# A change to a kernel

A Trainium2 kernel in raw Bass. Each change is traced through the code before it is run; then its result is given, and at the end why.

## The inputs

The reference program's inputs, by name, type and shape:

~~~text
x: float32 [6250, 256]
src: int32 [100000]
dst: int32 [100000]
L0_gnn_W: float32 [256, 256]
L0_gnn_bias: float32 [256]
L0_mix_Wqkv: float32 [256, 768]
L0_mix_Wproj: float32 [256, 256]
L0_mix_bproj: float32 [256]
L0_mix_ln_g: float32 [256]
L0_mix_ln_b: float32 [256]
L0_mix_Wg1: float32 [256, 64]
L0_mix_bg1: float32 [64]
L0_mix_Wg2: float32 [64, 256]
L0_mix_bg2: float32 [256]
L0_ffn_attention_mask: float32 [8, 1, 1, 512]
L0_ffn_wr: float32 [256, 1]
L0_ffn_br: float32 [1]
L0_ffn_w1: float32 [256, 1024]
L0_ffn_b1: float32 [1024]
L0_ffn_w2: float32 [1024, 256]
L0_ffn_b2: float32 [256]
~~~

## The kernel

This version passes the check below. Parts that the changes do not touch are left out, as marked.

~~~python
import itertools
import struct
from contextlib import ExitStack, contextmanager
import concourse.bass as bass
from concourse import mybir
F32 = mybir.dt.float32
BF16 = mybir.dt.bfloat16
F16 = mybir.dt.float16
I32 = mybir.dt.int32
ALU = mybir.AluOpType
ACT = mybir.ActivationFunctionType
AX = mybir.AxisListType
NODES, C, EDGES = 6250, 256, 100000
P = 125
NW = NODES // P
NPAIR = NW // 2
EP, EC = 125, EDGES // 125
GH = C // 4
HID = 4 * C
HC = HID // 128
KEEP = NODES // 2 - 1
EPS = 1e-5
TILE = 128
COLS = 1024
LOGF = 10
NB = 34
GROUP = 2
GEDGE = GROUP * TILE
ROUND = NB // GROUP
HOTS = 8
NOH = HOTS * GROUP
NBLK = (EDGES + GEDGE - 1) // GEDGE
NROUND = NBLK // ROUND
assert NROUND * ROUND == NBLK
LAG = 2
NXR = 4
MERGE_DOWN_TO = {4: 3, 5: 4, 6: 6, 7: 8}
HCH = 200
NHIST = EC // HCH
RUN = 4
COLBITS, ROWBITS = 13, 7
NOROW, NOWIN, BASE = 127, 63, 0x20000000
EMPTY = struct.unpack("<f", struct.pack("<I", BASE | NOWIN << COLBITS + ROWBITS | NOROW << COLBITS))[0]
PART = 2 * C
NEWTON = 3
TOP = 15
NPARTS = 3
DIGIT = 3
LEVELS = (1 << DIGIT) - 1
SUM_PARTS = 5
SUM_OF = NW // SUM_PARTS
LOW = 17
COARSE = 6
STEPS = 3, 6
SEARCH = sum(STEPS)
IDX_PARTS = ((0, 4), (4, 8), (8, 12), (12, ROUND))
NB_KT = 2
PEEK_FROM, PEEK, PEEK_LEAD = 16, 11, -17
KMAX_AT = PEEK * (NPAIR - 1 - PEEK_FROM) - PEEK_LEAD + 8
HELD = 24
HIST_AT = (3, 13, 23)
WSS_AT = 2
KEYS_AT = 34
FIRST_ROWS = (NB + 7) // 8
MAINS_FIRST = (3, 7)
LEADS = (2, 12, 15, 20, 33)
XCH = 10
NXL = NW // XCH
EARLY = 768
KT_BANK = (4, 5)
EARLY_LOG = 8
SPRAY = 112
SPILL = 4
def gps_layer(nc, x, src, dst, W, bias, Wqkv, Wproj, bproj, ln_g, ln_b, Wg1, bg1, Wg2, bg2,
              wr, br, w1, b1, w2, b2, out):
    table = nc.dram_tensor("table", (NODES, PART), F16, kind="Internal").ap()
    ctx = ExitStack()
    with ctx:
        def sb(name, shape, dt=F32):
            return ctx.enter_context(nc.sbuf_tensor(name, shape, dt))
        def sem(name):
            return ctx.enter_context(nc.semaphore(name))
        bank = [ctx.enter_context(nc.psum_tensor(f"bank{i}", [128, 512], F32)) for i in range(8)]
# ... lines 84 to 129 left out
        WT = sb("WT", [128, 2, C])
# ... lines 131 to 154 left out
        deg = sb("deg", [P, NW])
        norm = sb("norm", [P, NW])
        nwt = sb("nwt", [P, 3, NW])
# ... lines 158 to 178 left out
        row_f = lnb_wide[0:1, :, :].rearrange("p a c -> p (a c)")
        ones_b = sb("ones_b", [128, 128], BF16)
        rows_b = sb("rows_b", [65, C], BF16)
        rows_h = sb("rows_h", [65, C], BF16)
        row_part = Wg1_in[0:1, :, :].rearrange("p a c -> p (a c)").bitcast(BF16)
# ... lines 184 to 196 left out
        xb = W_in[0:P, 0, :]
        xm = keyA[0:P, 0 * C:1 * C]
        wz1 = sb("wz1", [P, 1])
        agg = WT[0:P, 0, :]
        low = WT[0:P, 1, :]
        x1 = keyA[0:P, 1 * C:2 * C]
        z = keyA[0:P, 2 * C:3 * C]
        zw = keyA[0:P, 3 * C:4 * C]
        zT = vv_all[:, :, :].rearrange("p a n -> p (a n)")[:, 0:2 * P].rearrange("p (c n) -> p c n", c=2)
# ... lines 206 to 208 left out
        wz = sb("wz", [P, NW])
        spent = spent_all[0:P, :]
        sel_i = spent[:, 0:NW].bitcast(I32)
        sel_m = spent[:, NW:2 * NW].bitcast(I32)
        half_k = spent[:, 2 * NW:4 * NW].rearrange("p (a w) -> p a w", a=2)
        mask = spent[:, 4 * NW:7 * NW].rearrange("p (a w) -> p a w", a=3)
        scr = spent[:, 11 * NW:(11 + LEVELS) * NW].bitcast(BF16)[:, 0:LEVELS * NW].rearrange("p (a w) -> p a w", a=LEVELS)
        level_sums = nwt[:, 2, 0:LEVELS]
        gsum = sb("gsum", [P, 1])
        eqsum = sb("eqsum", [P, 1])
        thr = sb("thr", [P, 2])
        want = sb("want", [P, 2])
        tmp1 = nwt[:, 0, 0:LEVELS]
        above = nwt[:, 1, 0:LEVELS + 1]
        coef = spent[:, 10 * NW:11 * NW]
        names = ("edges wload wmain const const2 wtp wev hotr hist stats normd rowsh wss wsc diag nwt bn bna bg1 kps cntp chain sortd "
                 "keyp tabs final issued outs xn tp hid main hgv gtp ghT gps gate hev split xstore "
                 "moved kT kmaxd cntd kmt kmx kmr kv ekv xnr ctxp sumcp sumtp sumtc vdone ctxn wqcp wqcd oh arrived visits freed due duerow selfused "
                 "op og pp xb xm sum xh low x1 st nt zed ge zwt ztp zT hp gelu yp yv base halves csum").split()
        s = {n: sem("s_" + n) for n in names}
        s_slot = [sem(f"s_slot{j}") for j in range(NB)]
        s_xr = [sem(f"s_xr{j}") for j in range(NXR)]
        s_hself = [sem(f"s_hself{j}") for j in range(2)]
        s_xt = [sem(f"s_xt{j}") for j in range(2)]
        s_tab = [sem(f"s_tab{j}") for j in range(NPARTS)]
        s_idx = [sem(f"s_idx{j}") for j in range(len(IDX_PARTS))]
        s_x = [sem(f"s_in{j}") for j in range(NXL)]
        def tab_landed(m, n):
            return 32 * len(range(n, m, NPARTS))
        block = ctx.enter_context(nc.Block())
        src_v = src.rearrange("(p j) -> p j", p=EP)
        dst_v = dst.rearrange("(p j) -> p j", p=EP)
        held = [of[:, :, :].rearrange("p a c -> p (a c)") for of in (w1_sb, w2_sb)] + [behind_hot_win]
        def turned_x(m, ahead=1):
            n = ahead * 2 * P
            if m < HELD:
                flat = held[m // 8][:, m % 8 * 2 * P:m % 8 * 2 * P + n]
                return flat.rearrange("p (w c n) -> p w c n", w=ahead, c=2)
            return xnT[:, m:m + ahead, :, :]
# ... lines 248 to 252 left out
        def at_head(eng, first, end):
            return nc.Fori(first, end, engines=(eng.engine,), head_slot={eng.engine: 0})
        @contextmanager
        def counted(eng, name, first, end):
            count = eng.alloc_register(name)
            eng.reg_mov(count, first)
            nc.br(name + "_loop", engines=(eng.engine,))
            with nc.body(name + "_loop", valid_engines=(eng.engine,)):
                q = eng.snap(count, min_val=0, max_val=NBLK - 1)
                eng.reg_add(count, count, 1)
                yield q, count
                eng.br_lt(count, end, on_true=name + "_loop", on_false=name + "_end")
            nc.switch_bb(name + "_end")
        @block.sync
        def _(sp):
# ... lines 268 to 283 left out
            for to, of in late:
                sp.dma_start(to, of).then_inc(s["wload"], 16)
            with nc.allow_non_contiguous_dma(reason="a short vector onto partitions"):
                sp.dma_start(b1_sb[:, :], b1.rearrange("(c p) -> p c", p=128)).then_inc(s["wload"], 16)
# ... lines 288 to 299 left out
            def table_rows(m):
                n = m % NPARTS
                sp.wait_ge(s["split"], m + 1)
                for lo, hi in row_parts:
                    sp.dma_start(tab_v[lo:hi, m, :], parts[lo:hi, n, :, :].rearrange("p a c -> p (a c)")).then_inc(s_tab[n], 16)
# ... lines 305 to 308 left out
            def indices(i, part):
                lo, hi = IDX_PARTS[part]
                sp.dma_start(idx_stage[:, lo * GROUP:hi * GROUP],
                             col_of[:, bass.ds(i * NB + lo * GROUP, (hi - lo) * GROUP)]).then_inc(s_idx[part], 16)
            def landed(i, k):
                for j in range(k * GROUP, (k + 1) * GROUP):
                    sp.wait_ge(s_slot[j], i * 16 + 16)
                sp.sem_inc(s["arrived"], 1)
                due = sp.value_load(due_row[0:1, bass.ds(i * ROUND + k, 1)], min_val=1, max_val=NBLK + 2 * NW + HOTS)
                sp.wait_ge(s["visits"], due)
                sp.sem_inc(s["freed"], 1)
# ... lines 320 to 335 left out
        def _(g):
            g.iota(iota_i[:, :], pattern=[[1, 128]], base=0, channel_multiplier=0).then_inc(s["const"], 1)
            g.iota(part_i[:, :], pattern=[[0, 1]], base=0, channel_multiplier=1).then_inc(s["const"], 1)
            g.memset(ident[:, :], 0.0).then_inc(s["const"], 1)
            g.memset(ones[:, :], 1.0).then_inc(s["const"], 1)
            g.memset(zeros[:, :], 0.0).then_inc(s["const"], 1)
            g.memset(vv_all[:, :, C:C + 1], 1.0).then_inc(s["const"], 1)
            g.wait_ge(s["const"], 6)
            g.affine_select(out=ident[:, :], in_=ident[:, :], compare_op=ALU.not_equal, fill=1.0, base=0,
                            pattern=[[-1, 128]], channel_multiplier=1).then_inc(s["const2"], 1)
            g.affine_select(out=lower[:, :], in_=ones[:, 0:128], compare_op=ALU.is_gt, fill=0.0, base=0,
                            pattern=[[1, 128]], channel_multiplier=-1).then_inc(s["const2"], 1)
            g.affine_select(out=heads[:, :], in_=ones[:, 0:128], compare_op=ALU.is_ge, fill=0.0, base=0,
                            pattern=[[-32, 4], [0, 32]], channel_multiplier=1).then_inc(s["const2"], 1)
            g.wait_ge(s["const2"], 3)
            g.affine_select(out=heads[:, :], in_=heads[:, :], compare_op=ALU.is_ge, fill=0.0, base=31,
                            pattern=[[32, 4], [0, 32]], channel_multiplier=-1).then_inc(s["const2"], 1)
            g.tensor_copy(ident_b[:, :], ident[:, :]).then_inc(s["const2"], 1)
            g.wait_ge(s["const2"], 5)
            g.wait_ge(s["wsc"], 1)
            for o in range(2):
                g.tensor_scalar(diag[:, o, :], ident[:, :], wun[:, o:o + 1], None, ALU.mult).then_inc(s["diag"], 1)
                g.tensor_scalar(diag[:, 2 + o, :], ident[:, :], b_col[:, o:o + 1], None, ALU.mult).then_inc(s["diag"], 1)
            for m in range(NW):
                j, n = m % 2, m % NPARTS
                g.wait_ge(s["hev"], m + 1)
                g.tensor_tensor(parts[:, n, 1, :], h_s[:, j, :], parts[:, n, 0, :], ALU.subtract).then_inc(s["split"], 1)
            for n in range(NPARTS):
                g.wait_ge(s_tab[n], tab_landed(NW, n))
            g.wait_ge(s["tabs"], 1)
            with at_head(nc.gpsimd, 0, NROUND) as i:
                for part, (lo, hi) in enumerate(IDX_PARTS):
                    g.wait_ge(s_idx[part], i * 16 + 16)
                    for k in range(lo, hi):
                        if k == ROUND - 6 // GROUP:
                            g.wait_ge(s["vdone"], 1)
                        g.wait_ge(s["freed"], i * ROUND + (k + 1))
                        g.sem_inc(s["issued"], 1)
                        for j in range(k * GROUP, (k + 1) * GROUP):
                            g.indirect_dma_start(
                                out=gath[:, j, :], out_offset=None, in_=table[:, :],
                                in_offset=bass.IndirectOffsetOnAxis(ap=idx_stage[:, j:j + 1],
                                                                    axis=0)).then_inc(s_slot[j], 16)
        @block.scalar
        def _(a):
# ... lines 381 to 389 left out
            for to, of in first:
                a.dma_start(to, of).then_inc(s["wmain"], 16)
            with nc.allow_non_contiguous_dma(reason="two short vectors onto partitions"):
                a.dma_start(lng[:, :], ln_g.rearrange("(c p) -> p c", p=128)).then_inc(s["wmain"], 16)
                a.dma_start(lnb[:, :], ln_b.rearrange("(c p) -> p c", p=128)).then_inc(s["wmain"], 16)
                a.dma_start(b_col[:, :], bias.rearrange("(c p) -> p c", p=128)).then_inc(s["wmain"], 16)
                a.dma_start(bg1_t[:, :], bg1.rearrange("(p a) -> p a", a=1)).then_inc(s["wmain"], 16)
            def unused(of):
                return of[:, :, :].rearrange("p a c -> p (a c)").bitcast(BF16).rearrange("p (a c) -> p a c", a=SPILL)
            for q in range(NXL):
# ... lines 400 to 416 left out
            for c in range(2):
                a.activation(Wg1_g[:, c, :], Wg1_in[:, c, :], ACT.Identity, scale=lng[:, c:c + 1]).then_inc(s["wev"], 1)
            a.wait_ge(s["wtp"], 1)
            a.activation(WT[:, :, :], bank[0][:, :].rearrange("p (c n) -> p c n", c=2), ACT.Copy).then_inc(s["wev"], 1)
            a.activation(WqT[:, :, :], bank[1][:, :].rearrange("p (c n) -> p c n", c=2), ACT.Copy).then_inc(s["wev"], 1)
            a.wait_ge(s["stats"], 1)
            def scaled(m):
                if m >= 2:
                    a.wait_ge(s["tp"], m - 1)
                a.activation(xn[:, m % 2, :], big_g[0:P, m, :], ACT.Identity, bias=nmr[:, m:m + 1],
                             scale=rstd[:, m:m + 1]).then_inc(s["xn"], 1)
            def stored(m):
                a.wait_ge(s["tp"], m + 1)
                if m == HELD:
                    a.wait_ge(s["hist"], NHIST + 1)
                a.activation(turned_x(m)[:, 0, :, :], bank[m % 2][:, 0:2 * P].rearrange("p (c n) -> p c n", c=2),
                             ACT.Copy).then_inc(s["xstore"], 1)
            def hidden_out(m):
                j = m % 2
                a.wait_ge(s["hid"], m + 1)
                a.activation(hg[:, j, :], bank[2][0:P, 0:GH], ACT.Identity,
                             scale=r2[:, m:m + 1]).then_inc(s["hgv"], 1)
            def activated(m):
                a.wait_ge(s["gtp"], m + 1)
                a.activation(hgT[0:GH, m % 2, :], bank[7][0:GH, 0:P], ACT.Gelu, bias=bg1_t[:, :]).then_inc(s["ghT"], 1)
            def gate_out(m):
                a.wait_ge(s["gps"], m + 1)
                a.activation(big_g[:, m, 0:2 * P], bank[6][:, 0:2 * P], ACT.Tanh, scale=0.5).then_inc(s["gate"], 1)
# ... lines 445 to 447 left out
            a.wait_ge(s["bg1"], 1)
            a.wait_ge(s["stats"], 2)
            for m in range(NW):
                if m + 1 < NW:
# ... lines 452 to 461 left out
            def h_out(m):
                j = m % 2
                n = m % NPARTS
                a.wait_ge(s["main"], m + 1)
                if m >= 2:
                    a.wait_ge(s["split"], m - 1)
                if m >= NPARTS:
                    a.wait_ge(s_tab[n], tab_landed(m, n))
                a.activation(h_s[:, j, :], bank[j][0:P, 0:C], ACT.Identity, scale=norm[:, m:m + 1])
                a.activation(parts[:, n, 0, :], bank[j][0:P, 0:C], ACT.Identity,
                             scale=norm[:, m:m + 1]).then_inc(s["hev"], 1)
            def exponents(m):
                j = m % 2
                a.wait_ge(s_xr[m % NXR], m // NXR * 16 + 16)
                if m >= 2:
                    a.wait_ge(s["ctxp"], m - 1)
                a.activation(x_n[:, j, 0:C], x_raw[:, m % NXR, :], ACT.Identity, bias=nmr[:, m:m + 1],
                             scale=rstd[:, m:m + 1]).then_inc(s["xnr"], 1)
                a.wait_ge(s["kv"], m + 1)
                a.activation(ek[:, j, :], bank[4 + j][0:P, 0:C], ACT.Exp).then_inc(s["ekv"], 1)
            def x_rows(m):
                if m >= NXR:
                    a.wait_ge(s["xnr"], m - NXR + 1)
                a.dma_start(x_raw[:, m % NXR, :], x_v[:, m, :]).then_inc(s_xr[m % NXR], 16)
            a.wait_ge(s["due"], 1)
            for m in range(NXR):
                x_rows(m)
            a.wait_ge(s["normd"], 1)
            for n in range(0, MAINS_FIRST[0]):
                h_out(n)
            a.wait_ge(s["kmt"], 1)
            a.activation(row_f[:, :], bank[3][0:1, C:2 * C], ACT.Copy, scale=-1.0).then_inc(s["kmx"], 1)
            a.activation(table_of[:, :], zeros[0:P, 0:1], ACT.Exp)
            for n in range(*MAINS_FIRST):
# ... lines 496 to 510 left out
            def loads(m, j):
                a.wait_ge(s["selfused"], m + 1)
                a.dma_start(hself[:, j, :], tab_v[:, bass.ds(m, 1), :].rearrange("p a c -> p (a c)")).then_inc(s_hself[j], 16)
                a.wait_ge(s["xm"], m + 1)
                a.dma_start(xt[:, j, :], x_v[:, bass.ds(m, 1), :].rearrange("p a c -> p (a c)")).then_inc(s_xt[j], 16)
            def hidden(m):
                a.wait_ge(s["ztp"], m + 2)
                a.activation(zT[:, :, :], bank[4][:, 0:2 * P].rearrange("p (c n) -> p c n", c=2),
                             ACT.Copy).then_inc(s["zT"], 1)
                for k in range(HC):
                    if k % 4 == 0:
                        a.wait_ge(s["hp"], m * 2 + (k // 4 + 1))
                        a.wait_ge(s["yp"], m + 1)
                    a.activation(hid[:, k, :], bank[5 + k // 4][:, (k % 4) * P:(k % 4 + 1) * P], ACT.Gelu_apprx_tanh,
                                 bias=b1_sb[:, k:k + 1]).then_inc(s["gelu"], 1)
            def window(w, j, first=False, last=False):
                if not last:
                    loads(w + 1, 1 - j)
                a.wait_ge(s["sum"], w + 1)
                a.wait_ge(s["x1"], w + 1)
                a.activation(low[:, :], bank[0][0:P, C:2 * C], ACT.Identity, scale=norm[:, bass.ds(w, 1)]).then_inc(s["low"], 1)
                if not first:
                    hidden(w - 1)
# ... lines 534 to 546 left out
        def _(t):
# ... lines 548 to 551 left out
            def histogram(n):
                t.wait_ge(s["hotr"], n + 1)
                for u in range(HCH):
                    last = t.matmul(bank[3][:, 0:NW], hot_row[:, u // RUN, :, u % RUN], hot_win[:, u // RUN, :, u % RUN],
                                    start=False, stop=False, skip_group_check=True)
                last.then_inc(s["hist"], 1)
# ... lines 558 to 577 left out
            def turn(m):
                t.wait_ge(s["xn"], m + 1)
                if m >= 2:
                    t.wait_ge(s["xstore"], m - 1)
                for c in range(2):
                    last = t.transpose(bank[m % 2][:, c * P:(c + 1) * P], xn[:, m % 2, c * 128:(c + 1) * 128], ident[0:P, 0:P])
                last.then_inc(s["tp"], 1)
            def hidden(m):
                t.wait_ge(s["xstore"], m + 1)
                if m:
                    t.wait_ge(s["hgv"], m)
                for c in range(2):
                    last = t.matmul(bank[2][0:P, 0:GH], turned_x(m)[:, 0, c, :], Wg1_g[:, c, :],
                                    start=c == 0, stop=c == 1)
                last.then_inc(s["hid"], 1)
            def keys(i):
                if i >= NB_KT:
                    t.wait_ge(s["kmaxd"], i - NB_KT + 1)
                for half in range(2):
                    for c in range(2):
                        last = t.matmul(bank[KT_BANK[i % NB_KT]][:, half * 2 * P:(half + 1) * 2 * P].rearrange("p (w n) -> p w n", w=2),
                                        qkv[:, c, C + half * 128:C + (half + 1) * 128], turned_x(2 * i, 2)[:, :, c, :],
                                        start=c == 0, stop=c == 1)
                last.then_inc(s["kT"], 1)
            def turn_gate(m):
                t.wait_ge(s["hgv"], m + 1)
                if m:
                    t.wait_ge(s["ghT"], m)
                t.transpose(bank[7][0:GH, 0:P], hg[:, m % 2, :], ident[0:P, 0:P]).then_inc(s["gtp"], 1)
            def gate(m):
                t.wait_ge(s["ghT"], m + 1)
                if m:
                    t.wait_ge(s["gate"], m)
                for half in range(2):
                    last = t.matmul(bank[6][:, half * P:(half + 1) * P], Wg2_b[:, half * 128:(half + 1) * 128], hgT[:, m % 2, :],
                                    start=True, stop=True)
                last.then_inc(s["gps"], 1)
# ... lines 615 to 635 left out
            def main(m):
                j = m % 2
                if m >= 2:
                    t.wait_ge(s["hev"], m - 1)
                for c in range(2):
                    t.matmul(bank[j][0:P, 0:C], xnT[:, m, c, :], WT[:, c, :], start=c == 0, stop=False)
                t.matmul(bank[j][0:P, 0:C], ones_b[0:65, 0:P], rows_h[:, :], start=False, stop=True).then_inc(s["main"], 1)
            def keys_of(m):
                j = m % 2
                if m >= 2:
                    t.wait_ge(s["ekv"], m - 1)
                for c in range(2):
                    t.matmul(bank[4 + j][0:P, 0:C], xnT[:, m, c, :], qkv[:, c, C:2 * C], start=c == 0, stop=False)
                t.matmul(bank[4 + j][0:P, 0:C], ones_b[0:65, 0:P], rows_b[:, :], start=False, stop=True).then_inc(s["kv"], 1)
            def contexts(m):
                j = m % 2
                t.wait_ge(s["xnr"], m + 1)
                t.wait_ge(s["ekv"], m + 1)
                for half in range(2):
                    last = t.matmul(bank[6 + half][:, 0:C + 1], ek[:, j, half * 128:(half + 1) * 128], x_n[:, j, 0:C + 1],
                                    start=m == 0, stop=m == NW - 1, skip_group_check=True)
                last.then_inc(s["ctxp"], 1)
            t.wait_ge(s["xstore"], NW)
            t.wait_ge(s["moved"], 16 * (HELD // 8))
            t.wait_ge(s["rowsh"], 1)
            for n in range(0, MAINS_FIRST[0]):
                main(n)
            t.wait_ge(s["kmaxd"], NPAIR + 1)
            for half in range(2):
                last = t.transpose(bank[3][0:1, C + half * 128:C + (half + 1) * 128], kmax[:, half:half + 1], ident[:, :])
            last.then_inc(s["kmt"], 1)
            t.wait_ge(s["gate"], NW)
            for n in range(*MAINS_FIRST):
                main(n)
            t.wait_ge(s["kmr"], 1)
            for m in range(NW):
                if m == KEYS_AT:
# ... lines 673 to 697 left out
            def sums(w, j, nth):
                first = t.value_load(first_block[0:1, bass.ds(w, 1)], min_val=0, max_val=NBLK - 1)
                end = t.value_load(end_block[0:1, bass.ds(w, 1)], min_val=1, max_val=NBLK)
                t.wait_ge(s_hself[j], nth * 16 + 16)
                t.wait_ge(s["x1"], w + 1)
                t.matmul(bank[0][:, 0:PART], ident_b[0:P, :], hself[:, j, :],
                         start=True, stop=False, skip_group_check=True).then_inc(s["selfused"], 1)
                with counted(t, f"sums{next(loops)}", first, end) as (q, upto):
# ... lines 706 to 710 left out
                    for u in range(GROUP):
# ... lines 712 to 715 left out
                        if u == 0:
                            last.wait_op(s["oh"], t.lower_val(made), "sem-ge")
                    last.then_inc(s["visits"], 1)
                t.matmul(bank[0][:, 0:8], ident_b[:, :], zeros_b[:, 0:8],
                         start=False, stop=True, skip_group_check=True).then_inc(s["sum"], 1)
            def attention(m):
                t.wait_ge(s["og"], m + 1)
                for half in range(2):
                    for c in range(2):
                        last = t.matmul(bank[1][:, half * P:(half + 1) * P], Wqc[:, c, half * 128:(half + 1) * 128],
                                        xnT[:, bass.ds(m, 1), c, :].rearrange("p a n -> p (a n)"), start=c == 0, stop=c == 1)
                last.then_inc(s["op"], 1)
            def project(m):
                t.wait_ge(s["og"], m + 2)
                t.wait_ge(s["xm"], m + 2)
                for c in range(2):
                    last = t.matmul(bank[3][0:P, 0:C], ogT[:, c, :], proj[:, c, :], start=c == 0, stop=c == 1)
                last.then_inc(s["pp"], 1)
            def count_marks(m):
                t.wait_ge(s["ge"], m + 1)
                return t.matmul(bank[2][0:P, 0:(1 << COARSE) - 1], ones_b[0:P, 0:P], reached[:, :],
                                start=False, stop=False, skip_group_check=True)
            def turn_z(m, count=True):
                t.wait_ge(s["zed"], m + 1)
                t.wait_ge(s["zT"], m + 1)
                if count:
                    count_marks(m)
                for c in range(2):
                    last = t.transpose(bank[4][:, c * P:(c + 1) * P], z[:, c * 128:(c + 1) * 128], ident[0:P, 0:P])
                last.then_inc(s["ztp"], 1)
            def up(m):
                t.wait_ge(s["zT"], m + 2)
                t.wait_ge(s["gelu"], m * HC + 1)
                for k in range(HC):
                    for c in range(2):
                        last = t.matmul(bank[5 + k // 4][:, (k % 4) * P:(k % 4 + 1) * P],
                                        w1_sb[:, c, k * 128:(k + 1) * 128], zT[:, c, :], start=c == 0, stop=c == 1)
                    if k % 4 == 3:
                        last.then_inc(s["hp"], 1)
            def down(m):
                t.wait_ge(s["yv"], m + 1)
                for k in range(HC):
                    if k % 4 == 0:
                        t.wait_ge(s["gelu"], m * HC + (k + 5))
                    last = t.matmul(bank[7][0:P, 0:C], hid[:, k, :], w2_sb[:, k, :], start=k == 0, stop=k == HC - 1)
                last.then_inc(s["yp"], 1)
            def window(w, j, nth, first=False, last=False):
                if not first:
                    sums(w, j, nth)
                    turn_z(w - 1)
                if not last:
                    attention(w + 1)
                if not first:
                    up(w - 1)
                if not first:
                    down(w - 1)
                if not last:
                    project(w + 1)
# ... lines 774 to 796 left out
            for n in range(SEARCH):
                t.wait_ge(s["csum"], n + 1)
                for c in range(SUM_PARTS):
                    last = t.matmul(bank[0][0:P, 0:LEVELS * SUM_OF].rearrange("p (a w) -> p a w", a=LEVELS), ones_b[0:P, 0:P],
                                    scr[:, :, c * SUM_OF:(c + 1) * SUM_OF], start=c == 0, stop=c == SUM_PARTS - 1)
                last.then_inc(s["cntp"], 1)
            t.wait_ge(s["csum"], SEARCH + 1)
            t.matmul(bank[0][0:P, 0:1], ones[0:P, 0:P], gsum[:, :], start=True, stop=True)
            t.matmul(bank[1][0:P, 0:1], lower[0:P, 0:P], eqsum[:, :], start=True, stop=True).then_inc(s["cntp"], 1)
# ... lines 806 to 809 left out
        def _(v):
            made = [0]
            def step(ins):
                made[0] += 1
                ins.then_inc(s["chain"], 1)
                v.wait_ge(s["chain"], made[0])
            v.wait_ge(s["const"], 6)
# ... lines 817 to 839 left out
            step(nc.vector.scalar_tensor_tensor(keyA[0:EP, 0:EC], row_i, -float(NW), keyA[0:EP, 0:EC], ALU.mult, ALU.add))
            step(nc.vector.tensor_copy(win_b, keyA[0:EP, 0:EC]))
            step(nc.vector.tensor_copy(e_int, keyA[0:EP, 0:EC]))
            def histogram(n, between=None, looks=()):
                if n:
                    v.wait_ge(s["hist"], n)
                wins, rows = (of[:, n * HCH:(n + 1) * HCH].rearrange("p (b j) -> p b j", j=RUN) for of in (win_b, row_b))
                for w in range(NW):
                    if w in looks:
                        peek()
                    nc.vector.tensor_scalar(hot_win[:, :, w, :], wins, float(w), None, ALU.is_equal)
                for r in range(P):
                    if between and r == P // 2:
                        between()
                    if NW + r in looks:
                        peek()
                    last = nc.vector.tensor_scalar(hot_row[:, :, r, :], rows, float(r), None, ALU.is_equal)
                last.then_inc(s["hotr"], 1)
            def split_row(rows, made_of, ready):
                v.wait_ge(s[made_of], ready)
                for k in range(3):
                    step(nc.vector.tensor_copy(rows[32 * k:32 * k + 1, :], row_f[:, :]))
                    if k < 2:
                        step(nc.vector.tensor_copy(row_part[:, :], row_f[:, :]))
                        step(nc.vector.tensor_tensor(row_f[:, :], row_f[:, :], row_part[:, :], ALU.subtract))
            def inverse_sqrt(to, of, t):
                step(nc.vector.tensor_scalar(t.bitcast(I32), of.bitcast(I32), 1, None, ALU.logical_shift_right))
                step(nc.vector.tensor_scalar(to.bitcast(I32), t.bitcast(I32), -1.0, float(0x5F3759DF), ALU.mult, ALU.add))
                for _ in range(NEWTON):
                    step(nc.vector.tensor_tensor(t, to, to, ALU.mult))
                    step(nc.vector.tensor_tensor(t, t, of, ALU.mult))
                    step(nc.vector.tensor_scalar(t, t, -0.5, 1.5, ALU.mult, ALU.add))
                    step(nc.vector.tensor_tensor(to, to, t, ALU.mult))
            step(nc.vector.memset(hot_row[:, :, P:128, :], 0.0))
            histogram(0)
            step(nc.vector.memset(keyA[:, :], EMPTY))
            step(nc.vector.tensor_scalar(e_int, e_int, COLBITS + ROWBITS, BASE, ALU.logical_shift_left, ALU.bitwise_or))
            step(nc.vector.tensor_scalar(row_i, row_i, COLBITS, None, ALU.logical_shift_left))
            step(nc.vector.tensor_tensor(e_int, e_int, row_i, ALU.bitwise_or))
            step(nc.vector.tensor_tensor(keyA[0:EP, 0:EC].bitcast(I32), e_int, col_of[0:EP, 0:EC], ALU.bitwise_or))
            cur = [keyA, keyB]
            stages = [0]
            peeks = [0]
            def peek():
                n = peeks[0]
                v.wait_ge(s["kT"], n + 1)
                nc.vector.tensor_reduce(kpart[:, n, :], bank[KT_BANK[n % NB_KT]][:, 0:4 * P].rearrange("p (h n) -> p h n", h=2),
                                        AX.X, ALU.max).then_inc(s["kmaxd"], 1)
                peeks[0] += 1
            def exchange(lo_in, hi_in, lo_out, hi_out, quarters=4, open_keys=True):
                nc.vector.tensor_tensor(lo_out, lo_in, hi_in, ALU.min).then_inc(s["chain"], 1)
                nc.vector.tensor_tensor(hi_out, lo_in, hi_in, ALU.max).then_inc(s["chain"], 1)
                made[0] += 2
                v.wait_ge(s["chain"], made[0])
                cur.reverse()
                if open_keys:
                    before = stages[0]
                    stages[0] += quarters
                    if peeks[0] < NPAIR and stages[0] >= PEEK * (peeks[0] - PEEK_FROM) - PEEK_LEAD:
                        peek()
                        if peeks[0] == NPAIR:
                            v.wait_ge(s["kmaxd"], NPAIR)
                            nc.vector.tensor_reduce(kmax[:, :], kpart[:, :, :].rearrange("p i h -> p h i"), AX.X,
                                                    ALU.max).then_inc(s["kmaxd"], 1)
                    if before < KMAX_AT <= stages[0]:
                        split_row(rows_b, "kmx", 1)
                        v.sem_inc(s["kmr"], 1)
            def distance(d):
                a, b = (k[:, :].rearrange("p (n two d) -> p n two d", two=2, d=d) for k in cur)
                exchange(a[:, :, 0, :], a[:, :, 1, :], b[:, :, 0, :], b[:, :, 1, :])
            def swap_blocks():
                step(nc.vector.transpose(cur[1][:, :], cur[0][:, :]))
                cur.reverse()
            def turn(m):
                step(nc.vector.tensor_scalar(cur[0][:, :], cur[0][:, :], sign[:, m:m + 1], None, ALU.mult))
            def local_stage(k, e, lo, hi, open_keys=True):
                size = 1 << k
                a, b = (q[:, lo:hi] for q in cur)
                if e == k - 1:
                    a, b = (q.rearrange("p (n s) -> p n s", s=size) for q in (a, b))
                    back = a[:, :, size - 1:size // 2 - 1:-1] if size > 2 else a[:, :, 1:2]
                    exchange(a[:, :, 0:size // 2], back, b[:, :, 0:size // 2], b[:, :, size // 2:size],
                             (hi - lo) // 256, open_keys)
                else:
                    a, b = (q.rearrange("p (n two d) -> p n two d", two=2, d=1 << e) for q in (a, b))
                    exchange(a[:, :, 0, :], a[:, :, 1, :], b[:, :, 0, :], b[:, :, 1, :], (hi - lo) // 256, open_keys)
# ... lines 926 to 928 left out
            def lead(lo, hi):
                for k, e in early[lo:hi]:
                    local_stage(k, e, 0, EARLY, open_keys=False)
# ... lines 932 to 946 left out
            def statistics():
                v.wait_ge(s["kps"], 1)
                nc.vector.tensor_tensor(bg1_t[:, :], bank[6][0:GH, 0:1], bg1_t[:, :], ALU.add).then_inc(s["bg1"], 1)
                v.wait_ge(s["wtp"], 1)
                step(nc.vector.tensor_copy(unscale[:, :], bank[2][0:P, 0:C]))
                step(nc.vector.tensor_copy(row_f[:, :], bank[2][0:1, C:2 * C]))
                v.wait_ge(s["bna"], NW)
                step(nc.vector.tensor_scalar(var[:, :], var[:, :], 1.0 / C, None, ALU.mult))
                step(nc.vector.tensor_scalar(nwt[:, 0, :], var[:, :], EPS, None, ALU.add))
                inverse_sqrt(rstd[:, :], nwt[:, 0, :], nwt[:, 1, :])
                step(nc.vector.tensor_tensor(nmr[:, :], mean_n[:, :], rstd[:, :], ALU.mult))
                v.sem_inc(s["stats"], 1)
                step(nc.vector.tensor_tensor(nwt[:, 0, :], var[:, :], rstd[:, :], ALU.mult))
                step(nc.vector.tensor_tensor(nwt[:, 0, :], nwt[:, 0, :], rstd[:, :], ALU.mult))
                step(nc.vector.tensor_scalar(nwt[:, 0, :], nwt[:, 0, :], EPS, None, ALU.add))
                inverse_sqrt(r2[:, :], nwt[:, 0, :], nwt[:, 1, :])
                v.sem_inc(s["stats"], 1)
            histogram(1, between=statistics)
            lead(LEADS[0], LEADS[1])
            peek()
            histogram(2, looks=(45, 80, 118, 155))
            split_row(rows_h, "wtp", 1)
            v.sem_inc(s["rowsh"], 1)
            lead(LEADS[1], LEADS[2])
            peek()
            lead(LEADS[2], LEADS[3])
            histogram(3, looks=(22, 55, 90, 125, 160))
            lead(LEADS[3], LEADS[4])
            v.wait_ge(s["hist"], NHIST + 1)
            nc.vector.tensor_copy(deg[:, :], bank[3][0:P, 0:NW]).then_inc(s["nwt"], 1)
            peek()
            v.wait_ge(s["nwt"], 1)
            step(nc.vector.tensor_scalar(nwt[:, 0, :], deg[:, :], 1.0, None, ALU.add))
            inverse_sqrt(norm[:, :], nwt[:, 0, :], nwt[:, 1, :])
            v.sem_inc(s["normd"], 1)
            for k, e in early[LEADS[4]:]:
                local_stage(k, e, 0, EARLY)
            peek()
            v.wait_ge(s["cntp"], 1)
            nc.vector.tensor_copy(cnt[:, :], bank[3][:, 64:64 + NW]).then_inc(s["cntd"], 1)
            v.wait_ge(s["cntd"], 1)
            step(nc.vector.tensor_tensor_scan(scan[:, :], ones[:, 0:NW], cnt[:, :], 0.0, ALU.mult, ALU.add))
            step(nc.vector.tensor_scalar(til_i[:, :], scan[:, :], 1.0 / GEDGE, 0.5 / GEDGE - 1.0, ALU.mult, ALU.add))
            step(nc.vector.tensor_copy(til[:, :], til_i[:, :]))
            step(nc.vector.tensor_scalar(til[:, :], til[:, :], 0.0, float(NBLK - 2), ALU.max, ALU.min))
            step(nc.vector.memset(first_block[:, 0:1], 0))
            step(nc.vector.tensor_copy(first_block[:, 1:NW], til[0:1, 0:NW - 1]))
            step(nc.vector.tensor_scalar(end_block[:, :], til[0:1, :], 2.0, None, ALU.add))
            peek()
            step(nc.vector.tensor_tensor(starts_upto[:, :, :],
                                         block_no[:, :].rearrange("p (k n) -> p k n", n=1).to_broadcast([128, ROUND, NW - 1]),
                                         til[:, 0:NW - 1].rearrange("p (n w) -> p n w", n=1).to_broadcast([128, ROUND, NW - 1]),
                                         ALU.is_ge))
            step(nc.vector.tensor_reduce(til[:, 0:ROUND], starts_upto[:, :, :], AX.X, ALU.add))
            step(nc.vector.scalar_tensor_tensor(til[:, 0:ROUND], til[:, 0:ROUND], 2.0, block_no[:, :], ALU.mult, ALU.add))
            nc.vector.tensor_scalar(visits_due[:, :], til[:, 0:ROUND], float(1 + HOTS), None, ALU.add).then_inc(s["due"], 1)
            peek()
            step(nc.vector.tensor_scalar(keyA[:, EARLY:COLS], keyA[:, EARLY:COLS], sign[:, 0:1], None, ALU.mult))
# ... lines 1005 to 1016 left out
                turn(m)
                if m >= 7:
                    a, b = cur
                    step(nc.vector.tensor_tensor(b[0:64, :], a[0:64, :], a[64:128, :], ALU.min))
                    step(nc.vector.tensor_tensor(b[64:128, :], a[0:64, :], a[64:128, :], ALU.max))
                    cur.reverse()
                if m >= 6:
                    a, b = cur
                    for q in (0, 64):
                        step(nc.vector.tensor_tensor(b[q:q + 32, :], a[q:q + 32, :], a[q + 32:q + 64, :], ALU.min))
                        step(nc.vector.tensor_tensor(b[q + 32:q + 64, :], a[q:q + 32, :], a[q + 32:q + 64, :], ALU.max))
                    cur.reverse()
                swap_blocks()
                for e in range(min(m, 5) - 1, -1, -1):
                    distance(1 << e)
                swap_blocks()
                for e in range(LOGF - 1, MERGE_DOWN_TO.get(m, 0) - 1, -1):
                    distance(1 << e)
            assert peeks[0] == NPAIR and stages[0] > KMAX_AT
            assert cur[0] is sorted_keys
            v.sem_inc(s["sortd"], 1)
            v.wait_ge(s["keyp"], 1)
            spare = cur[1]
            keys_f = spare[:, :].rearrange("q (b p) -> q b p", b=8)
            keys_i = spare[:, :].bitcast(I32).rearrange("q (b p) -> q b p", b=8)
            col_b = col_of[:, :].rearrange("q (p b) -> q b p", b=8)
            for lo, hi in ((0, FIRST_ROWS), (FIRST_ROWS, 128)):
                for h in range(2):
                    step(nc.vector.tensor_copy(keys_f[:, h * 4:(h + 1) * 4, lo:hi],
                                               bank[2 + h][:, :].rearrange("q (b p) -> q b p", b=4)[:, :, lo:hi]))
                nc.vector.tensor_scalar(col_b[:, :, lo:hi], keys_i[:, :, lo:hi], (1 << COLBITS) - 1, None,
                                        ALU.bitwise_and).then_inc(s["tabs"], 1)
            step(nc.vector.tensor_scalar(cur[0][:, :].bitcast(I32).rearrange("q (b p) -> q b p", b=8), keys_i, COLBITS,
                                         (1 << ROWBITS + 6) - 1, ALU.logical_shift_right, ALU.bitwise_and))
            nc.vector.tensor_copy(row_of[:, :].rearrange("q (p b) -> q b p", b=8),
                                  cur[0][:, :].bitcast(I32).rearrange("q (b p) -> q b p", b=8)).then_inc(s["tabs"], 1)
            v.wait_ge(s["tabs"], 3)
            for n in ("x1", "og", "yv"):
                v.sem_inc(s[n], 1)
            v.sem_inc(s["xm"], 2)
            v.wait_ge(s["xnr"], NW)
            loops = itertools.count()
            def bounds_of(m):
                return (v.value_load(first_block[0:1, bass.ds(m, 1)], min_val=0, max_val=NBLK - 1),
                        v.value_load(end_block[0:1, bass.ds(m, 1)], min_val=1, max_val=NBLK))
# ... lines 1062 to 1076 left out
            def base_of(m):
                return big_g[0:P, bass.ds(m, 1), :].rearrange("p a c -> p (a c)")
            def gated(m):
                v.wait_ge(s["op"], m + 2)
                v.wait_ge(s["pp"], m + 1)
                nc.vector.scalar_tensor_tensor(ogT[:, :, :], big_g[:, bass.ds(m, 1), 0:2 * P].rearrange("p a (c n) -> p (a c) n", c=2),
                                               1.0, bank[1][:, 0:2 * P].rearrange("p (c n) -> p c n", c=2),
                                               ALU.add, ALU.mult).then_inc(s["og"], 1)
            def mixed(m, j, nth):
                v.wait_ge(s_xt[j], nth * 16 + 16)
                nc.vector.tensor_tensor(xb[:, :], xt[:, j, :], bproj_bc[:, :], ALU.add).then_inc(s["xb"], 1)
                v.wait_ge(s["xb"], m + 1)
                v.wait_ge(s["pp"], m + 2)
                nc.vector.tensor_tensor(xm[:, :], bank[3][0:P, 0:C], xb[:, :], ALU.add).then_inc(s["xm"], 1)
            def normed(w):
                wi = bass.ds(w, 1)
                v.wait_ge(s["xm"], w + 3)
                v.wait_ge(s["sum"], w + 1)
                v.wait_ge(s["low"], w + 1)
                nc.vector.scalar_tensor_tensor(agg[:, :], bank[0][0:P, 0:C], norm[:, wi], low[:, :],
                                               ALU.mult, ALU.add).then_inc(s["xh"], 1)
                v.wait_ge(s["xh"], w * 2 + 1)
                v.sem_inc(s["issued"], 1)
                nc.vector.tensor_tensor(agg[:, :], agg[:, :], unscale[:, :], ALU.mult).then_inc(s["xh"], 1)
                v.wait_ge(s["xh"], w * 2 + 2)
                v.sem_inc(s["issued"], 1)
                nc.vector.tensor_tensor(x1[:, :], agg[:, :], xm[:, :], ALU.add).then_inc(s["x1"], 1)
                v.wait_ge(s["x1"], w + 2)
                nc.vector.bn_stats(bn[:, 0, :], x1[:, :]).then_inc(s["st"], 1)
                v.wait_ge(s["st"], w * 2 + 1)
                v.sem_inc(s["issued"], 1)
                nc.vector.bn_aggr(mv2[:, :], bn[:, 0, :]).then_inc(s["st"], 1)
                v.wait_ge(s["st"], w * 2 + 2)
                var, root, t0 = rs2[:, 0:1], rs2[:, 1:2], rs2[:, 2:3]
                ops = [lambda: nc.vector.tensor_scalar(var, mv2[:, 1:2], EPS, None, ALU.add),
# ... lines 1112 to 1118 left out
                for n, op in enumerate(ops):
                    op().then_inc(s["nt"], 1)
                    v.wait_ge(s["nt"], w * len(ops) + (n + 1))
                v.wait_ge(s["ztp"], w + 1)
                nc.vector.tensor_scalar(z[:, :], x1[:, :], mv2[:, 0:1], root, ALU.subtract, ALU.mult).then_inc(s["zed"], 1)
                v.wait_ge(s["zed"], w + 1)
                nc.vector.tensor_tensor_reduce(out=zw[:, :], in0=z[:, :], in1=wr_bc[:, :], scale=1.0, scalar=0.0,
                                               op0=ALU.mult, op1=ALU.add, accum_out=wz1[:, :]).then_inc(s["zwt"], 1)
                nc.vector.tensor_tensor(base_of(w), x1[:, :], z[:, :], ALU.add).then_inc(s["base"], 1)
                v.wait_ge(s["zwt"], w + 1)
                nc.vector.scalar_tensor_tensor(wz[:, wi], wz1[:, :], 0.0, br_bc[:, :], ALU.add, ALU.add).then_inc(s["base"], 1)
                v.wait_ge(s["base"], w * 2 + 2)
                nc.vector.tensor_scalar(reached[:, :], marks[:, :], wz[:, wi], None, ALU.is_le).then_inc(s["ge"], 1)
            def fed(m):
                v.wait_ge(s["yp"], m + 2)
                nc.vector.tensor_tensor(y_all[:, bass.ds(m, 1), :].rearrange("p a c -> p (a c)"), bank[7][0:P, 0:C],
                                        b2_bc[:, :], ALU.add).then_inc(s["yv"], 1)
            def window(w, j, nth, first=False, last=False):
                bounds = None if last else bounds_of(w + 1)
                normed(w)
                if not last:
                    gated(w + 1)
                    hots(w + 1, bounds)
                if not first and not last:
                    fed(w - 1)
                if not last:
                    mixed(w + 1, 1 - j, nth)
# ... lines 1146 to 1173 left out
            window(NW - 1, 1, NPAIR, last=True)
            v.wait_ge(s["base"], 2 * NW)
            wz_i = wz[:, :].bitcast(I32)
            step(nc.vector.tensor_scalar(sel_m[:, :], wz_i, 31, -0x80000000, ALU.arith_shift_right, ALU.bitwise_or))
# ... lines 1178 to 1180 left out
            def low_part():
                step(nc.vector.tensor_scalar(sel_i[:, :], sel_m[:, :], (1 << LOW) - 1, None, ALU.bitwise_and))
                nc.vector.tensor_copy(half_k[:, 1, :], sel_i[:, :]).then_inc(s["halves"], 1)
            def last_but_one():
                fed(NW - 2)
# ... lines 1186 to 1192 left out
            def raised(part, bit):
                step(nc.vector.scalar_tensor_tensor(thr[:, part:part + 1], above[:, LEVELS:LEVELS + 1], float(1 << bit),
                                                    thr[:, part:part + 1], ALU.mult, ALU.add))
            for part in range(2):
                if part:
                    v.wait_ge(s["halves"], 1)
                    step(nc.vector.tensor_scalar(mask[:, 0, :], half_k[:, 0, :], thr[:, 0:1], None, ALU.is_gt))
                    step(nc.vector.tensor_scalar(mask[:, 1, :], half_k[:, 0, :], thr[:, 0:1], None, ALU.is_equal))
# ... lines 1201 to 1206 left out
                for bit in range(first_bit, -1, -DIGIT):
                    nc.vector.tensor_tensor(scr[:, :, :], half_k[:, part:part + 1, :].to_broadcast([P, LEVELS, NW]),
                                            tmp1[:, :].rearrange("p (a n) -> p a n", n=1).to_broadcast([P, LEVELS, NW]),
                                            ALU.is_ge).then_inc(s["csum"], 1)
                    counts += 1
                    if bit < first_bit:
                        raised(part, bit + DIGIT)
                        if part == 0:
                            aside.pop(0)()
                    v.wait_ge(s["csum"], counts - 1)
                    if bit:
                        step(nc.vector.tensor_scalar(tmp1[:, :], iota_f[0:P, 1:LEVELS + 1], float(1 << bit - DIGIT),
# ... lines 1219 to 1229 left out
            nc.vector.tensor_scalar(mask[:, 0, :], half_k[:, 1, :], thr[:, 1:2], None, ALU.is_gt, ALU.add,
                                    accum_out=gsum[:, :]).then_inc(s["csum"], 1)
            step(nc.vector.tensor_tensor_scan(mask[:, 2, :], ones[0:P, 0:NW], mask[:, 1, :], 0.0, ALU.mult, ALU.add))
            v.wait_ge(s["cntp"], SEARCH + 3)
# ... lines 1234 to 1239 left out
            for w in range(NW):
                if w == NW - 2:
                    v.wait_ge(s["yv"], NW)
                if w == NW - 1:
                    fed(w)
# ... lines 1245 to 1247 left out
_INS = ["x", "src", "dst", "L0_gnn_W", "L0_gnn_bias", "L0_mix_Wqkv", "L0_mix_Wproj", "L0_mix_bproj", "L0_mix_ln_g",
        "L0_mix_ln_b", "L0_mix_Wg1", "L0_mix_bg1", "L0_mix_Wg2", "L0_mix_bg2", "L0_ffn_wr", "L0_ffn_br",
        "L0_ffn_w1", "L0_ffn_b1", "L0_ffn_w2", "L0_ffn_b2"]
def kernel(**inputs):
# ... lines 1252 to 1257 left out
    for name in _INS:
        a = _np.ascontiguousarray(inputs[name])
        arrays[f"in_{name}"] = a
        args.append(nc.dram_tensor(f"in_{name}", a.shape, _mybir.dt.from_np(a.dtype), kind="ExternalInput").ap())
    args.append(nc.dram_tensor("out_0", (NODES, C), _mybir.dt.float32, kind="ExternalOutput").ap())
# ... lines 1263 to 1266 left out
~~~

## The check

Each version is built for the chip and then run in the instruction-level simulator with its race detector on. The run must end, and the outputs must be finite and agree with the reference within bounds. A version can fail by a data race, a semaphore race, a deadlock, NaN or inf, wrong values, a read of memory that it has not written, or a refusal by the build. The simulator fills memory that was never written with NaN and refuses most reads of bytes that still belong to an earlier tile.

## Change 1, to the kernel above

~~~diff
--- before.py
+++ after.py
@@ -56,11 +56,10 @@
 IDX_PARTS = ((0, 4), (4, 8), (8, 12), (12, ROUND))
 NB_KT = 2
 PEEK_FROM, PEEK, PEEK_LEAD = 16, 11, -17
-KMAX_AT = PEEK * (NPAIR - 1 - PEEK_FROM) - PEEK_LEAD + 8
 HELD = 24
 HIST_AT = (3, 13, 23)
 WSS_AT = 2
-KEYS_AT = 34
+KEYS_AT = 39
 FIRST_ROWS = (NB + 7) // 8
 MAINS_FIRST = (3, 7)
 LEADS = (2, 12, 15, 20, 33)
@@ -224,7 +223,7 @@
         names = ("edges wload wmain const const2 wtp wev hotr hist stats normd rowsh wss wsc diag nwt bn bna bg1 kps cntp chain sortd "
                  "keyp tabs final issued outs xn tp hid main hgv gtp ghT gps gate hev split xstore "
                  "moved kT kmaxd cntd kmt kmx kmr kv ekv xnr ctxp sumcp sumtp sumtc vdone ctxn wqcp wqcd oh arrived visits freed due duerow selfused "
-                 "op og pp xb xm sum xh low x1 st nt zed ge zwt ztp zT hp gelu yp yv base halves csum").split()
+                 "op og pp xb xm sum xh low x1 st nt zed ge zwt ztp zT hp gelu yp yv base halves csum pooled").split()
         s = {n: sem("s_" + n) for n in names}
         s_slot = [sem(f"s_slot{j}") for j in range(NB)]
         s_xr = [sem(f"s_xr{j}") for j in range(NXR)]
@@ -356,7 +355,36 @@
             for o in range(2):
                 g.tensor_scalar(diag[:, o, :], ident[:, :], wun[:, o:o + 1], None, ALU.mult).then_inc(s["diag"], 1)
                 g.tensor_scalar(diag[:, 2 + o, :], ident[:, :], b_col[:, o:o + 1], None, ALU.mult).then_inc(s["diag"], 1)
+            pooled = [0]
+            def step(ins):
+                pooled[0] += 1
+                ins.then_inc(s["pooled"], 1)
+                g.wait_ge(s["pooled"], pooled[0])
+            def split_row(rows):
+                for k in range(3):
+                    step(g.tensor_copy(rows[32 * k:32 * k + 1, :], row_f[:, :]))
+                    if k < 2:
+                        step(g.tensor_copy(row_part[:, :], row_f[:, :]))
+                        step(g.tensor_tensor(row_f[:, :], row_f[:, :], row_part[:, :], ALU.subtract))
+            g.wait_ge(s["stats"], 1)
+            split_row(rows_h)
+            g.sem_inc(s["rowsh"], 1)
+            g.wait_ge(s["nwt"], 1)
+            of, t = nwt[:, 0, :], nwt[:, 1, :]
+            step(g.tensor_scalar(of, deg[:, :], 1.0, None, ALU.add))
+            step(g.tensor_scalar(t.bitcast(I32), of.bitcast(I32), 1, None, ALU.logical_shift_right))
+            step(g.tensor_scalar(norm[:, :].bitcast(I32), t.bitcast(I32), -1.0, float(0x5F3759DF), ALU.mult, ALU.add))
+            for _ in range(NEWTON):
+                step(g.tensor_tensor(t, norm[:, :], norm[:, :], ALU.mult))
+                step(g.tensor_tensor(t, t, of, ALU.mult))
+                step(g.tensor_scalar(t, t, -0.5, 1.5, ALU.mult, ALU.add))
+                step(g.tensor_tensor(norm[:, :], norm[:, :], t, ALU.mult))
+            g.sem_inc(s["normd"], 1)
             for m in range(NW):
+                if m == MAINS_FIRST[0]:
+                    g.wait_ge(s["kmx"], 1)
+                    split_row(rows_b)
+                    g.sem_inc(s["kmr"], 1)
                 j, n = m % 2, m % NPARTS
                 g.wait_ge(s["hev"], m + 1)
                 g.tensor_tensor(parts[:, n, 1, :], h_s[:, j, :], parts[:, n, 0, :], ALU.subtract).then_inc(s["split"], 1)
@@ -855,13 +883,6 @@
                         peek()
                     last = nc.vector.tensor_scalar(hot_row[:, :, r, :], rows, float(r), None, ALU.is_equal)
                 last.then_inc(s["hotr"], 1)
-            def split_row(rows, made_of, ready):
-                v.wait_ge(s[made_of], ready)
-                for k in range(3):
-                    step(nc.vector.tensor_copy(rows[32 * k:32 * k + 1, :], row_f[:, :]))
-                    if k < 2:
-                        step(nc.vector.tensor_copy(row_part[:, :], row_f[:, :]))
-                        step(nc.vector.tensor_tensor(row_f[:, :], row_f[:, :], row_part[:, :], ALU.subtract))
             def inverse_sqrt(to, of, t):
                 step(nc.vector.tensor_scalar(t.bitcast(I32), of.bitcast(I32), 1, None, ALU.logical_shift_right))
                 step(nc.vector.tensor_scalar(to.bitcast(I32), t.bitcast(I32), -1.0, float(0x5F3759DF), ALU.mult, ALU.add))
@@ -893,7 +914,6 @@
                 v.wait_ge(s["chain"], made[0])
                 cur.reverse()
                 if open_keys:
-                    before = stages[0]
                     stages[0] += quarters
                     if peeks[0] < NPAIR and stages[0] >= PEEK * (peeks[0] - PEEK_FROM) - PEEK_LEAD:
                         peek()
@@ -901,9 +921,6 @@
                             v.wait_ge(s["kmaxd"], NPAIR)
                             nc.vector.tensor_reduce(kmax[:, :], kpart[:, :, :].rearrange("p i h -> p h i"), AX.X,
                                                     ALU.max).then_inc(s["kmaxd"], 1)
-                    if before < KMAX_AT <= stages[0]:
-                        split_row(rows_b, "kmx", 1)
-                        v.sem_inc(s["kmr"], 1)
             def distance(d):
                 a, b = (k[:, :].rearrange("p (n two d) -> p n two d", two=2, d=d) for k in cur)
                 exchange(a[:, :, 0, :], a[:, :, 1, :], b[:, :, 0, :], b[:, :, 1, :])
@@ -965,8 +982,6 @@
             lead(LEADS[0], LEADS[1])
             peek()
             histogram(2, looks=(45, 80, 118, 155))
-            split_row(rows_h, "wtp", 1)
-            v.sem_inc(s["rowsh"], 1)
             lead(LEADS[1], LEADS[2])
             peek()
             lead(LEADS[2], LEADS[3])
@@ -975,10 +990,6 @@
             v.wait_ge(s["hist"], NHIST + 1)
             nc.vector.tensor_copy(deg[:, :], bank[3][0:P, 0:NW]).then_inc(s["nwt"], 1)
             peek()
-            v.wait_ge(s["nwt"], 1)
-            step(nc.vector.tensor_scalar(nwt[:, 0, :], deg[:, :], 1.0, None, ALU.add))
-            inverse_sqrt(norm[:, :], nwt[:, 0, :], nwt[:, 1, :])
-            v.sem_inc(s["normd"], 1)
             for k, e in early[LEADS[4]:]:
                 local_stage(k, e, 0, EARLY)
             peek()
@@ -1032,7 +1043,7 @@
                 swap_blocks()
                 for e in range(LOGF - 1, MERGE_DOWN_TO.get(m, 0) - 1, -1):
                     distance(1 << e)
-            assert peeks[0] == NPAIR and stages[0] > KMAX_AT
+            assert peeks[0] == NPAIR
             assert cur[0] is sorted_keys
             v.sem_inc(s["sortd"], 1)
             v.wait_ge(s["keyp"], 1)
~~~

### Trace

1. Hunks in order. The constants drop `KMAX_AT` and move `KEYS_AT` from 34 to 39. The names add `pooled`. The GpSimd block gains `step`, `split_row(rows_h)` after `stats`, the computation of `norm` after `nwt`, and `split_row(rows_b)` at m == 3; it now increments `rowsh`, `normd` and `kmr`. The Vector block loses `split_row`, its call inside `exchange`, its call after `histogram(2)`, and the `norm` steps. The assert keeps only `peeks[0] == NPAIR`. Buffers touched: `row_f` (row 0 of `lnb_wide`), `row_part` (row 0 of `Wg1_in`), `rows_h`, `rows_b`, `deg`, `nwt`, `norm`. No PSUM bank changes its accessor.

2. Does any new GpSimd operand lie in PSUM? The new steps read `row_f`, `row_part`, `deg`, `nwt` and `norm`, all SBUF. Vector still does `nc.vector.tensor_copy(deg[:, :], bank[3][0:P, 0:NW])`. The Trainium skill's PSUM page forbids GpSimd in PSUM, and nothing here violates that.

3. Do the Pool steps wait for each other? `split_row` makes 3 copies to rows and, for k = 0 and 1, a copy and a subtraction: 3 + 4 = 7 steps. The first call takes `pooled` from 0 to 7. The norm part adds 3 + 3 * 4 = 15, giving 22; the second split gives 29. Each `step` increments on the instruction and then waits for that exact value. Only this engine increments `pooled`, so a single increment is in flight. The copy from partition 0 to partition 32 or 64 crosses Q7 cores, which the skill's GPSIMD page warns about for consecutive Pool instructions, and the wait covers it.

4. Who writes `row_f` before the first split? Statistics does `step(nc.vector.tensor_copy(row_f[:, :], bank[2][0:1, C:2 * C]))`, waits for it on `chain`, and later does `v.sem_inc(s["stats"], 1)`. GpSimd waits `stats` >= 1. Vector has no other write of `row_f` in the printed lines. The second writer is ScalarE, `a.activation(row_f[:, :], bank[3][0:1, C:2 * C], ...)`, after `a.wait_ge(s["normd"], 1)`. GpSimd raises `normd` only after all 22 steps, so the first split's reads are over. The second split waits `kmx` >= 1, the increment on that activation.

5. Is `row_part` free that early? It overlays `Wg1_in[0:1]`, which ScalarE reads in `a.activation(Wg1_g[:, c, :], Wg1_in[:, c, :], ...)`. Formerly Vector wrote it after `histogram(2)`, hence after `hist` >= 2. Now the first write follows `stats` >= 1, which follows `kps` >= 1, `wtp` >= 1 and `bna` >= NW. In ScalarE order the two `Wg1_g` activations come before `a.wait_ge(s["wtp"], 1)`. That wait by itself does not make `stats` imply the reads are done. Whether PE waits for `wev` before `kps` or `wtp`, or before `histogram(0)`, which Vector awaits with `hist` >= 1 before statistics, stands in left-out lines. This stays the riskiest place, neither closed nor shown as a race.

6. Who clears the other rows of `rows_h` and `rows_b`? Those lines are left out. If Vector does it at the start, `stats` carries it. The new split writes only rows 0, 32 and 64, as before.

7. Is `nwt` shared at the same time? Statistics writes `nwt[:, 0, :]` and `[:, 1, :]`, all through `step`, so every access ends before Vector reaches the `deg` copy. GpSimd waits `nwt` >= 1, the increment of the `deg` copy, then writes both slices. After that Vector goes to early stages, `cnt`, `scan`, `til` and the sort. The next printed users of `nwt` are `level_sums`, `tmp1` and `above` at the end, after windows whose `low` values come from ScalarE after `normd`. This closes in both directions.

8. Who reads `norm`? ScalarE in `h_out(0)` after `normd`. Vector in `normed(w)` formerly relied on its own chain; now it waits `low` >= w + 1, and ScalarE raises `low` after it has passed `normd`. The left-out part of `hots` is not guessed at.

9. Is the value still right? `of` = deg + 1; then the shift, the multiply by -1 plus 0x5F3759DF, and three Newton rounds of the same four operations, with the same operands as `inverse_sqrt`. Fp32 rounding of the seed is absorbed by the rounds. Legality of an int32 `logical_shift_right` tensor_scalar on GpSimd: the Trainium skill does not say. That leaves a build risk that no printed line settles.

10. Does the new order deadlock? GpSimd's first new wait is `stats` 1, whose printed waits need `kps`, `wtp` and `bna`. The earlier GpSimd output `diag` is already issued. Next is `nwt` 1, which needs `hist` >= 5 and Vector's peeks; none of the printed waits for these needs `rowsh`, `normd` or a `split`. PE waits for `rowsh` only after `xstore` NW. Then `main(0)` to `main(2)` run; main(2) waits `hev` 1.

11. ScalarE: h_out(2) waits `split` >= 1, made by GpSimd's m = 0, before the new block. At m == 3 GpSimd has done splits 0, 1 and 2 and waits `kmx`. ScalarE needs `kmt`, and PE gives it after three mains and `kmaxd` >= 26. Vector supplies 25 peeks plus one and no longer waits for `kmx`. So `kmx` rises, GpSimd finishes `rows_b`, raises `kmr`, and goes on to split 3. h_out(3) needs `split` 2 and h_out(4) needs `split` 3, both already there; h_out(5) needs `split` 4, which needs `hev` 4 from h_out(3). A middle trip, m = 20, and the last, m = 49, are the same as before. No cycle.

12. What went with Vector's wait for `kmx`? PE still waits `kmr` before its loop, and `kmr` follows `kmx`, so ScalarE's read of bank 3 precedes any later PE write there. `kmax` has its last Vector write before `kmaxd` 26. `rows_b` is read by `keys_of` after `kmr`. Nothing printed on Vector touches `row_f` or `row_part` again.

13. `KEYS_AT` = 39 is still below NW = 50, so the branch `if m == KEYS_AT:` is met once. Its body is left out. `before` is used nowhere after its removal, and no printed line still names `KMAX_AT` or Vector's `split_row`. One more semaphore: the printed names and arrays stay below the 256 on the core, of which some are reserved.

14. Weighing: the semaphore hand-overs of `row_f`, `norm`, `nwt`, `rows_b` and `kmr` are complete, and the wait graph has no cycle. Two risks remain open: the earlier write of `row_part` against ScalarE's read of `Wg1_in`, and the int32 shift on GpSimd. Neither is established by a printed line. The forecast is a pass; the riskiest new access is the `row_part` write, which rests on `g.wait_ge(s["stats"], 1)` together with PE's left-out waits.

Verdict before the run: it passes the check (chance of passing: 62 in 100).

### Result

The version was refused by the build.

~~~text
AssertionError: tensor_scalar on nc.gpsimd: op0=logical_shift_right and op1=bypass must each be one of bypass, add, subtract, mult, max, min, is_equal, is_gt, is_ge, is_le, is_lt, the Pool engine's TENSOR_SCALAR op set (neuron-cc: NCC_IXCG966 "Instruction engine check failed (Pool)"; a bit-vector op pair is a Vector-engine-only form there, NCC_IBIR766). not_equal and the bit-vector ops run on nc.vector.tensor_scalar; divide, pow, mod and abs_max on neither engine's tensor_scalar
  line 1274, in kernel: gps_layer(nc, *args)
  line 334, in gps_layer: @block.gpsimd
  line 375, in _: step(g.tensor_scalar(t.bitcast(I32), of.bitcast(I32), 1, None, ALU.logical_shift_right))
~~~

## Trying a fix

Step 9 left this open: line 375 gives `logical_shift_right` to `g.tensor_scalar`, outside the Pool set. The repair needs the seed from allowed operations. `mult` by -0.5, then `add`, replaces halving and negating, keeping the work on GpSimd; the other new `tensor_scalar` calls use only `add` and `mult`.

~~~diff
--- before.py
+++ after.py
@@ -373,6 +373,5 @@
             of, t = nwt[:, 0, :], nwt[:, 1, :]
             step(g.tensor_scalar(of, deg[:, :], 1.0, None, ALU.add))
-            step(g.tensor_scalar(t.bitcast(I32), of.bitcast(I32), 1, None, ALU.logical_shift_right))
-            step(g.tensor_scalar(norm[:, :].bitcast(I32), t.bitcast(I32), -1.0, float(0x5F3759DF), ALU.mult, ALU.add))
+            step(g.tensor_scalar(norm[:, :].bitcast(I32), of.bitcast(I32), -0.5, float(0x5F3759DF), ALU.mult, ALU.add))
             for _ in range(NEWTON):
                 step(g.tensor_tensor(t, norm[:, :], norm[:, :], ALU.mult))
~~~

Every new Pool `tensor_scalar` now uses `add` or `mult`. The seed differs only by conversion rounding and the dropped half bit, which three Newton rounds absorb. `t` is first written by the squaring, and `pooled` counts 28 steps in all by itself. The remaining risks are another Pool build rule on the mixed-dtype steps and the earlier `row_part` write over `Wg1_in`, whose ordering rests on left-out waits. A pass is more likely than not. Chance of passing: 68 in 100.

The patched version failed with a data race.

~~~text
RaceCondition: Single-core race (core 0)
WRITE(Wg1_in) without proper synchronization with prior op READ(Wg1_in) which is Activation instruction #112, but this WRITE is only synchronized with Activation instructions through #111.
Prior Instruction I-1529 : ACT Activation wait:S[s_wmain]>=144 out=[dt.float32@Wg1_g_set:[[128, 128], [1, 64]]] in=[dt.float32@Wg1_in_set:[[128, 128], [1, 64]], 0, dt.float32@lng_set:[[2, 128], [1, 1]], 0] func=ActivationFunctionType.Identity  update:S[s_wev]++1
Current Instruction I-913 :  PL TensorCopy wait:S[s_pooled]>=1 out=[dt.bfloat16@Wg1_in_set:[[256, 1], [1, 256]]] in=[dt.float32@lnb_wide_set:[[256, 1], [1, 256]]]  update:S[s_pooled]++1
~~~

### A second try, on top of the first

The first fault is gone; the build passed and a race that it hid shows, where step 5 left it open. Pool's `step(g.tensor_copy(row_part[:, :], row_f[:, :]))` writes row 0 of `Wg1_in`, while Activation #112, a `Wg1_g` read, is ordered only through #111. The `stats` wait thus does not cover it. Vector formerly wrote there after `hist` >= 2; moving `split_row(rows_h)` lost that order. A repair must order both `Wg1_g` activations before the write. ScalarE raises `xn` in `scaled`, defined and necessarily called after them, so `xn` >= 1 covers both, whatever left-out lines add to `wev`. Only `scaled` raises `xn` in printed lines, and later increments come from the same engine in order. The second split follows `kmx`, later still.

~~~diff
--- before.py
+++ after.py
@@ -368,4 +368,5 @@
                         step(g.tensor_tensor(row_f[:, :], row_f[:, :], row_part[:, :], ALU.subtract))
             g.wait_ge(s["stats"], 1)
+            g.wait_ge(s["xn"], 1)
             split_row(rows_h)
             g.sem_inc(s["rowsh"], 1)
~~~

The Pool write now follows an Activation increment later than both reads, so the reported race closes. `scaled(0)` waits for `stats` and likely `bg1`, neither of which needs Pool's new outputs; `rowsh` is wanted only after `xstore` reaches NW, so no cycle appears. `pooled` is unchanged. What remains is a race on another overlay through left-out lines, such as an early reader of `norm`, or a wrong order behind `KEYS_AT`. A pass is likely. Chance of passing: 77 in 100.

The patched version passed the check.

The last run confirms both edits for the check; the version was not run on a chip. The patch cures both faults. Waiting for `xn` also holds Pool until one `scaled` activation ends, more than the two `Wg1_in` reads need; a wait on `wev` is another place, with its count resting on left-out lines. Correction to "a `Wg1_g` read": Activation #112 reads `Wg1_in` and writes `Wg1_g`. The call of `scaled(0)` stands in left-out lines, and the `bg1` wait before it was guessed.

## Why change 1 failed

The first rule comes from the builder's message: a Pool `tensor_scalar` takes no bit-vector op. Before the change the shift ran on Vector, where it is allowed.

The second rule is that a write over bytes that another engine read earlier must be ordered behind the last of those reads. The race detector showed that `stats` did not reach that far. Before the change, the write of `row_part` came behind Vector's wait for `hist` >= 2, which likely carried the order through PE's left-out waits.

On a chip. The build refuses this version, so no program exists and nothing reaches a chip.

The trace in hindsight. Step 9 raised the "Legality of an int32 `logical_shift_right` tensor_scalar on GpSimd", and step 14 then forecast a pass with that question open. Step 2 tested the new Pool operands for memory, not each opcode for the engine. The printed code gave a warning: the Pool `tensor_scalar` calls before the change use `ALU.mult`, while every printed shift or bitwise `tensor_scalar` is on `nc.vector`. That is a warning, not proof.

Step 5's doubt about `row_part` over `Wg1_in` was right, and the first try's run answered it: with the build refusal gone, the race appeared. Step 5 had already seen that the printed waits did not close it, so it too spoke against the forecast. Step 3 is wrong that the copy from partition 0 to partition 32 or 64 crosses Q7 cores: the cores are counted from the start partition of each operand, so one core does each of these one-partition steps. That error did no harm, as the wait is there in any case. The recount of 7, 22 and 29 `pooled` steps holds; in the patched version the totals are 7, 21 and 28.

To carry over. When arithmetic moves from Vector to Pool, check every op of each `tensor_scalar` against the op set that Pool accepts, shifts and bitwise ops first. Then check that each buffer that the moved steps overwrite still has a wait behind its last reader, since the old engine's waits do not move along. While either question is open, it speaks against forecasting a pass.
